# A change to a kernel

A Trainium2 kernel in raw Bass. Each change is traced through the code before it is run; then its result is given, and at the end why.

## The inputs

From the reference program:

~~~python
kernel_name = 'mk_metaformer_d2_conv_nchw1024_r4_6d2b71'
~~~

The reference program's inputs, by name, type and shape:

~~~text
x: float32 [16, 256, 16, 16]
L0_conv_conv_w: float32 [8, 8]
L0_conv_conv_b: float32 [8]
L0_conv_gn_w: float32 [8]
L0_conv_gn_b: float32 [8]
L0_ffn_gate_w: float32 [8, 256]
L0_ffn_w1: float32 [8, 512, 256]
L0_ffn_w2: float32 [8, 256, 512]
L0_ffn_w3: float32 [8, 512, 256]
L1_conv_weight: float32 [256, 256]
L1_conv_bias: float32 [256, 1]
L1_ffn_gate_w: float32 [256, 8]
L1_ffn_gate_b: float32 [8]
L1_ffn_w1: float32 [8, 256, 1024]
L1_ffn_b1: float32 [8, 1024]
L1_ffn_w2: float32 [8, 1024, 256]
L1_ffn_b2: float32 [8, 256]
~~~

## The kernel

This version passes the check below. Parts that the changes do not touch are left out, as marked.

~~~python
from contextlib import ExitStack
import concourse.bass as bass
from concourse import mybir
ALU = mybir.AluOpType
ACT = mybir.ActivationFunctionType
AX = mybir.AxisListType
F32 = mybir.dt.float32
F16 = mybir.dt.float16
I32 = mybir.dt.int32
U32 = mybir.dt.uint32
P = 128
NB, C, HW = 16, 256, 16
L = HW * HW
KC = C // P
HB = NB // 2
UT = L // P
NT = NB * UT
CG = 8
NG = P // CG
E = 8
FH = (512, 1024)
TILE = 256
TILES = (2 * NB * L + E * TILE) // TILE
GROUPS = TILES * TILE // P
XSCALE = 1024.0
BIG = 2.0 ** 14
def bass_metaformer(nc, x, conv_w, conv_b, gn_w, gn_b, gate0, w1, w2, w3, weight, bias,
                    gate1, gate1_b, v1, b1, v2, b2, out):
    ctx = ExitStack()
    with ctx:
        def sb(name, shape, dt=F32):
            return ctx.enter_context(nc.sbuf_tensor(name, shape, dt))
        def sem(name):
# ... lines 34 to 42 stand in the diff
        yb = bank[6]
        misc = bank[7]
        tok = sb("tok", [P, NT, C])
        region = sb("region", [P, 8192])
        wreg = sb("wreg", [P, 32768])
        line = region[:, 0:2048].rearrange("p (r k b l) -> p r k b l", r=2, k=KC, b=NB)
        sig = region[:, 2048:4096].rearrange("p (r k b l) -> p r k b l", r=2, k=KC, b=NB)
        rows = region[:, :].bitcast(F16).rearrange("p (t c) -> p t c", t=NT)
        gate_act = region[:, 0:2048].rearrange("p (h n) -> p h n", h=4)
# ... lines 52 to 60 stand in the diff
        w1_s = wreg[:, 0:8192].bitcast(F16).rearrange("p (e k s n) -> p e k s n", e=E, k=KC, s=2)
        w3_s = wreg[:, 8192:16384].bitcast(F16).rearrange("p (e k s n) -> p e k s n", e=E, k=KC, s=2)
        w2_s = wreg[:, 16384:24576].bitcast(F16).rearrange("p (e c s n) -> p e c s n", e=E, c=4, s=2)
        stage0 = wreg[:, 24576:30720].rearrange("p (j m n) -> p j m n", j=2, m=3)
        PIECES = 32
# ... lines 66 to 80 left out
        xn = sb("xn", [P, 2, UT, C])
        xt = sb("xt", [P, 2, KC, L])
        ident = sb("ident", [P, P])
# ... lines 84 to 89 left out
        st = st_lg[:, 0:NT * 6].rearrange("p (t s) -> p t s", s=6)
        tmp = st_lg[:, NT * 6:].rearrange("p (q t) -> p q t", q=4)
        logits = st_lg[:, 0:NT * E].rearrange("p (t e) -> p t e", e=E)
        st_gn = xt[:, 0].rearrange("p k n -> p (k n)")[:, 0:384].rearrange("p (n s) -> p n s", s=6)
        x_cols = xt[:].rearrange("p j k n -> p (j k n)").bitcast(F16).rearrange(
            "p (j r s k n) -> p j r s k n", j=2, r=2, s=2, k=KC)
# ... lines 96 to 104 stand in the diff
        xn_all, xt_all = (v.rearrange("p j a c -> p (j a c)") for v in (xn[:], xt[:]))
        hot_lane = xn_all[:, 0:8 * P // 2].bitcast(F16).rearrange("p (b n) -> p b n", n=P)
        by_choice = lambda v: v.rearrange("p (k t) -> p k t", k=2)
        slot_i, lane_i, group_i = (by_choice(xn_all[:, 512 + 64 * q:576 + 64 * q].bitcast(U32)) for q in range(3))
# ... lines 109 to 111 left out
        hot_one = xt_all[:, 8 * GROUPS:12 * GROUPS].bitcast(F16).rearrange("p (b n) -> p b n", n=GROUPS)
        pad_f, sum_f, to_f = (xn_all[:, 704 + GROUPS * q:704 + GROUPS * (q + 1)] for q in range(3))
        conv1_wt = sb("conv1_wt", [P, KC, C])
        gate_w = sb("gate_w", [P, 2, KC, E])
# ... lines 116 to 121 stand in the diff
        bounds = sb("bounds", [P, E + 1], I32)
        routed = sb("routed", [P, C])
        moves = routed[:, 0:2 * GROUPS + 12].bitcast(U32).rearrange("p (g m) -> p g m", m=2)
        before16 = routed[:, 2 * GROUPS + 12:2 * GROUPS + 12 + P // 2].bitcast(F16)
# ... lines 126 to 129 left out
        lane = sb("lane", [P, 3])
# ... lines 131 to 135 left out
        fac = [sb("fac", [P, 3, E]), next(own1).rearrange("p (m e) -> p m e", m=3)]
# ... lines 137 to 140 left out
        step = sem("vector_step")
        consts = sem("consts")
        params = sem("params")
        x_loaded = [sem(f"x_loaded_{q}") for q in range(4)]
        x_turned, x_copied = sem2("x_turned"), sem2("x_copied")
        stats = sem("stats")
        var_ready, sd_ready = sem("var_ready"), sem("sd_ready")
        norm_order = {0: 1, 4: 2, 1: 3, 2: 4, 3: 5}
        xn_ready, xn_turned, xt_ready, xt_used = sem2("xn_ready"), sem2("xn_turned"), sem2("xt_ready"), sem2("xt_used")
        bd_ready, lines_ready, gates_psum, sig_ready = sem("bd_ready"), sem("lines_ready"), sem("gates_psum"), sem("sig_ready")
        signed, pool_mid, gated_by_pool = sem("signed"), sem("pool_mid"), sem("gated_by_pool")
        gated_mid, gn_stats = sem("gated_mid"), sem("gn_stats")
        logit_ready, logit_turned, logit_sub, logit_exp = sem("logit_ready"), sem("logit_turned"), sem("logit_sub"), sem("logit_exp")
# ... lines 154 to 160 stand in the diff
                body(i)
        def image_rows(v):
            return v.rearrange("p (b h w) -> p b h w", b=NB, h=HW)
# ... lines 164 to 170 left out
        def free(eng, semaphore, count):
            if not isinstance(count, int) or count > 0:
                eng.wait_ge(semaphore, count)
        scratch = wreg[:, 32256:32768]
        nat_loaded, nat_turned, nat_copied, bias_loaded = sem("nat_loaded"), sem("nat_turned"), sem("nat_copied"), sem("bias_loaded")
        small_psum, small_ready = sem("small_psum"), sem("small_ready")
        gates_loaded = sem("gates_loaded")
        two = lambda name: [sem(f"{name}{f}") for f in range(2)]
        rows_hi, rows_ready = sem2("rows_hi"), sem2("rows_ready")
        logits_kept, exp_in, exp_out = sem2("logits_kept"), two("exp_in"), two("exp_out")
        hots_ready, counts_psum, moves_ready, rows_stored = two("hots_ready"), two("counts_psum"), two("moves_ready"), two("rows_stored")
# ... lines 182 to 190 stand in the diff
        sum_loaded, summed, peak1_ready = [sem(f"sum_loaded{j}") for j in range(3)], sem("summed"), sem("peak1_ready")
        v_loaded, pieces_passed = sem2("v_loaded"), sem("pieces_passed")
        stage_loaded = sem2("stage_loaded")
        w_scale, w_turned, w_hi, w_lo = two("w_scale"), sem("w_turned"), sem("w_hi"), sem("w_lo")
        before_again = sem("before_again")
        fac_ready = two("fac_ready")
        xr_loaded, xc_ready = ([two(f"{name}{r}_") for r in range(2)] for name in ("xr_loaded", "xc_ready"))
        z_ready, silu_done, hid_ready, hi_ready, lo_ready = two("z_ready"), two("silu_done"), sem("hid_ready"), two("hi_ready"), two("lo_ready")
        y_ready, y_copied, y_free = two("y_ready"), two("y_copied"), two("y_free")
        bias_added, conv_added = sem2("bias_added"), sem2("conv_added")
# ... lines 201 to 207 left out
        def _(sp):
            for q in range(4):
                sp.dma_start(x_in[:, 4 * q:4 * q + 4].rearrange("p b k n -> p (b k) n"),
                             x[4 * q:4 * q + 4].rearrange("b (k p) l -> p (b k) l", p=P)).then_inc(x_loaded[q], 16)
            sp.dma_start(conv1_nat, weight.rearrange("(q p) i -> p q i", p=P)).then_inc(nat_loaded, 16)
            sp.dma_start(gate0_nat, gate0).then_inc(nat_loaded, 16)
            sp.dma_start(b1_nat, b1.rearrange("e (c n) -> (e c) n", n=P)).then_inc(nat_loaded, 16)
            sp.dma_start(small8[:, 0:CG], conv_w.rearrange("o i -> i o"), allow_slow_non_contiguous=True).then_inc(params, 16)
            for c, v in enumerate((conv_b, gn_w, gn_b)):
                sp.dma_start(small8[:, CG + c:CG + c + 1], v.rearrange("(c a) -> c a", a=1)).then_inc(params, 16)
            sp.dma_start(gate_w[:, 1], gate1.rearrange("(k p) e -> p k e", p=P)).then_inc(gates_loaded, 16)
            def load_stage0(e, j, loaded):
                for m, w in enumerate((w1, w3)):
                    sp.dma_start(stage0[:, j, m].rearrange("p (c d) -> p c d", c=4),
                                 w[bass.ds(e, 1)].rearrange("a (c p) d -> p (a c) d", p=P)).then_inc(loaded[j], 16)
                sp.dma_start(stage0[:, j, 2].rearrange("p (c h) -> p c h", c=KC),
                             w2[bass.ds(e, 1)].rearrange("a (c p) h -> p (a c) h", p=P)).then_inc(loaded[j], 16)
# ... lines 225 to 239 stand in the diff
                free(sp, summed, n - 2)
                load_half(sp, sum_in[:, n % 3], n % 2, n // 2).then_inc(sum_loaded[n % 3], 16)
            with sp.Fori(0, HB // 2 - 1) as h:
                for j in range(2):
                    store_rows(0, 2 * h + j)
                    sp.wait_ge(peak_ready, 2 * h + j + 1)
# ... lines 246 to 251 stand in the diff
                for j in range(2):
                    sp.wait_ge(w_turned, 6 * (2 * i + j - 1))
                    load_stage0(2 * i + j, j, stage_loaded)
            def turn_rows(f, n):
                for r in range(2):
# ... lines 257 to 263 stand in the diff
                                 split_v[e, :, q * 2 * FH[1]:(q + 1) * 2 * FH[1]]).then_inc(v_loaded[e % 2], 16)
            def turn_tiles(f):
                sp.wait_ge(moves_ready[f], 1)
# ... lines 267 to 269 left out
                for e in range(E):
                    with sp.Fori(edges[e], edges[e + 1]) as n:
                        sp.wait_ge(z_ready[f], 4 * n + 4)
                        turn_rows(f, n + 2)
                    if f == 1 and e < E - 2:
                        with sp.Fori(edges[e + 1], edges[e + 1] + 1) as m:
                            sp.wait_ge(y_ready[1], m)
# ... lines 277 to 302 stand in the diff
            ones, wide_i = scratch[:, 0:P], scratch[:, 2 * P:3 * P].bitcast(I32)
            nc.gpsimd.memset(ones, 1.0).then_inc(consts, 1)
            nc.gpsimd.memset(ident[:], 0.0).then_inc(consts, 1)
# ... lines 306 to 310 left out
            nc.gpsimd.iota(int_e[:, 1, 1:3], [[P, 2]], base=(2 * NT + 1) * P, channel_multiplier=1).then_inc(consts, 1)
            pool.wait_ge(consts, 8)
            nc.gpsimd.tensor_copy(count16[:], wide_i).then_inc(consts, 1)
            nc.gpsimd.tensor_copy(lane[:], int_e[:, 1, 0:3]).then_inc(consts, 1)
# ... lines 315 to 328 left out
            nc.gpsimd.tensor_copy(ident16[:], ident[:]).then_inc(consts, 1)
# ... lines 330 to 334 left out
            for n, (r, k) in enumerate(((0, 0), (0, 1), (1, 1))):
# ... lines 336 to 339 left out
                gate_by_rows(nc.gpsimd, r, k).then_inc(pool_mid, 1)
                pool.wait_ge(pool_mid, n + 1)
                gate_by_columns(nc.gpsimd, r, k).then_inc(gated_by_pool, 1)
            def fetch(f, b, r, row_list):
                nc.gpsimd.indirect_dma_start(x_rows[:, b, r, :], None, rows_x[f],
                                             bass.IndirectOffsetOnAxis(ap=row_list, axis=0)
                                             ).then_inc(xr_loaded[r][f], 16)
            def after(n, waits):
                with pool.Fori(n, n + 1) as m:
                    waits(m)
# ... lines 350 to 352 left out
            def feed_experts(f):
                if f == 0:
                    pool.wait_ge(peak1_ready, 1)
                    nc.gpsimd.memset(piece_out[:, 2].rearrange("p m s n -> p (m s n)"), 0.0)
                    spread_peaks(1)
# ... lines 358 to 364 stand in the diff
                to, bias_of = ((gate_b[:], gate1_b), (b2_all, b2))[f]
                pool.dma_start(to, bias_of.partition_broadcast(P)).then_inc(y_free[f], 16)
                def put(n, copied):
                    pool.wait_ge(y_free[f], 32 * n + 16)
                    nc.gpsimd.tensor_copy(put_now[:], moves[:, bass.ds(2 * n, 2), 1]).then_inc(puts_copied[f], 1)
                    after(n, lambda m: pool.wait_ge(puts_copied[f], m + 1))
# ... lines 371 to 377 stand in the diff
                    nc.gpsimd.tensor_copy(fetch_now[:], moves[:, bass.ds(2 * n, 2), 0]).then_inc(fetches_copied[f], 1)
                    after(n, lambda m: pool.wait_ge(fetches_copied[f], m + 1))
# ... lines 380 to 387 stand in the diff
                with pool.Fori(0, total // 2) as p:
# ... lines 389 to 393 left out
                def all_done(m):
                    for r in range(2):
                        pool.wait_ge(xr_loaded[r][f], 16 * m + 48)
                    pool.wait_ge(y_free[f], 32 * m + 48)
# ... lines 398 to 415 left out
        def _(pe):
            def norm_turn(s, i, j):
                pe.wait_ge(xn_ready[j], HB * s + i + 1)
                free(pe, xt_ready[j], HB * s + i)
                to = turn[j][:].rearrange("p (k n) -> p k n", k=KC)
# ... lines 421 to 424 left out
            def turn_images(i):
                for j in range(2):
                    pe.wait_ge(x_loaded[i // 2], 16)
                    free(pe, x_copied[j], i)
                    to = turn[j][:].rearrange("p (h c) -> p h c", h=UT)
# ... lines 430 to 471 left out
            def turn_gated(i, j):
                pe.wait_ge(mix_out[j], i + 1)
                free(pe, mix_added[j], i)
                to = turn[j][:].rearrange("p (h c) -> p h c", h=UT)
# ... lines 476 to 536 left out
            def up(f, e, h, b):
                ws = (w1_s, w3_s) if f == 0 else (v_s,)
                for c in (2 * h, 2 * h + 1):
                    for m, w in enumerate(ws):
                        z, at = (zb[c], m) if f == 0 else (zb[h], c % 2)
                        to = z[:, at * TILE:(at + 1) * TILE]
# ... lines 543 to 609 left out
            for j in range(2):
                mix_channels(HB - 1, j)
# ... lines 612 to 628 stand in the diff
                act.wait_ge(var_ready, norm_order[s])
                r, v = (rstd[:], var[:]) if s < 4 else (rstd_gn, var_gn)
                act.activation(r, v, ACT.Sqrt).then_inc(sd_ready, 1)
            def copy_images(i):
                for j in range(2):
                    act.wait_ge(x_turned[j], i + 1)
                    act.activation(tok[:, bass.ds(4 * i + 2 * j, UT), :].rearrange("p h c -> p (h c)"),
                                   turn[j][:], ACT.Copy).then_inc(x_copied[j], 1)
            pairs(act, copy_images)
            act.wait_ge(nat_turned, 1)
            act.activation(conv1_wt[:].rearrange("p k c -> p (k c)"), zb[0][:], ACT.Copy).then_inc(nat_copied, 1)
            act.activation(gate_w[:, 0].rearrange("p k e -> p (k e)"), zb[1][:, 0:KC * E], ACT.Copy).then_inc(nat_copied, 1)
            act.activation(b1_t[:].rearrange("p e c -> p (e c)"), zb[1][:, 64:128], ACT.Copy).then_inc(nat_copied, 1)
# ... lines 642 to 675 left out
            def to_columns(s, i, j):
                act.wait_ge(xn_turned[j], HB * s + i + 1)
                free(act, xt_used[j], HB * (s - 1) + i)
                act.activation(xt[:, j].rearrange("p k n -> p (k n)"), turn[j][:], ACT.Copy).then_inc(xt_ready[j], 1)
            def route(f):
                deviation(2 * f + 1)
                def units(i):
                    for j in range(2):
                        act.wait_ge(xn_ready[j], HB * (2 * f + 1) + i + 1)
                        act.activation(rows[:, bass.ds(4 * i + 2 * j, UT), 0:C], xn[:, j], ACT.Copy, scale=XSCALE
                                       ).then_inc(rows_hi[j], 1)
                        to_columns(2 * f + 1, i, j)
# ... lines 688 to 693 stand in the diff
                        if b % 2 == 0:
                            act.activation(hot_group[:, b, 0], hot_one[:, b], ACT.Copy, scale=lane[:, 0:1])
                        act.activation(hot_group[:, b, 1], hot_one[:, b], ACT.Copy,
                                       scale=id_f[:, b % 2, bass.ds(4 * i + b // 2, 1)]).then_inc(ids_listed, 1)
# ... lines 698 to 705 left out
            def split_hi(n):
                with act.Fori(n, n + 1) as m:
                    act.wait_ge(piece_loaded, 32 * m + 32)
                for m in range(2):
                    act.activation(piece_out[:, bass.ds(n % 3, 1), m, 0].rearrange("p j n -> p (j n)"),
                                   piece_in[:, bass.ds(n % 2, 1), m].rearrange("p j n -> p (j n)"), ACT.Copy,
                                   scale=scl[1][:, bass.ds(n % PIECES // 4, 1), m:m + 1].rearrange("p a b -> p (a b)")
# ... lines 713 to 720 left out
            def experts(f, edges):
                halves = FH[f] // (2 * P)
                act.wait_ge(fac_ready[f], 1)
                for e in range(E):
                    with act.Fori(edges[e], edges[e + 1]) as n:
                        for h in range(halves):
                            if f == 0:
                                for c in (2 * h, 2 * h + 1):
                                    act.wait_ge(z_ready[0], 2 * halves * n + c + 1)
                                    act.activation(gate_act[:, h, (c % 2) * TILE:(c % 2 + 1) * TILE], zb[c][:, 0:TILE], ACT.Silu,
                                                   scale=fac[f][:, 0, e:e + 1]).then_inc(silu_done[f], 1)
# ... lines 732 to 741 left out
                        if f == 0:
                            split_hi(n)
# ... lines 744 to 751 stand in the diff
            edges = []
            for e in range(E):
                for q in range(6):
                    act.wait_ge(w_turned, 6 * e + q + 1)
                    m, k = divmod(q, 2)
                    to = (w1_s, w3_s)[m][:, e, k, 0, :] if m < 2 else w2_s[:, e, 2 * k:2 * k + 2, 0, :]
                    src = zb[q][:] if m < 2 else turn[k][:].rearrange("p (c n) -> p c n", c=2)
                    act.activation(to, src, ACT.Copy, scale=scl[0][:, e, m:m + 1]).then_inc(w_hi, 1)
# ... lines 760 to 768 left out
            with act.Fori(0, HB) as i:
                for j in range(2):
# ... lines 771 to 788 stand in the diff
            def chain(ins):
                done[0] += 1
                ins.then_inc(step, 1)
                dve.wait_ge(step, done[0])
            def deviations(s, count, eps):
# ... lines 794 to 801 left out
                dve.tensor_scalar(v, b[0], eps, None, ALU.add).then_inc(var_ready, 1)
# ... lines 803 to 934 left out
            def route(f):
# ... lines 936 to 942 left out
                def units(i, i_odd, before=None):
# ... lines 944 to 949 left out
                    for j in range(2):
                        dve.wait_ge(rows_hi[j], HB * f + i + 1)
                        at = rows[:, bass.ds(4 * i + 2 * j, UT), :]
# ... lines 953 to 983 left out
                dve.tensor_tensor(hots16[:], hot1, hot2, ALU.add).then_inc(hots_ready[f], 1)
                if f == 0:
                    chain(dve.tensor_tensor(red[:, 0, :], top[:, 0, :], top[:, 1, :], ALU.add))
# ... lines 987 to 995 stand in the diff
                chain(dve.memset(eq, 1.0))
                for e in range(E):
                    last = dve.tensor_tensor_scan(incl[:, :, e], eq[:, :, e], tot[:, :, e], 0.0, ALU.mult, ALU.add)
# ... lines 999 to 1024 left out
                def lists(i):
                    for b in range(8):
                        q, k = divmod(b, 2)
                        at = lambda v: v[:, k, bass.ds(4 * i + q, 1)]
# ... lines 1029 to 1034 left out
                        dve.tensor_scalar(hot_one[:, b], count16[:, 0:GROUPS], at(group_f), None, ALU.is_equal).then_inc(listed, 1)
# ... lines 1036 to 1039 left out
                for h in range(2):
                    chain(dve.tensor_scalar(by_half(pad_f, h), by_half(id_sum, h), 0.0, lane[:, 1 + h:2 + h],
                                            ALU.is_equal, ALU.mult))
# ... lines 1043 to 1052 stand in the diff
                dve.wait_ge(peak_spread[f], 1)
                chain(dve.tensor_scalar(at(pw).bitcast(U32), at(peak_all).bitcast(U32), 0x7F800000, None, ALU.bitwise_and))
                chain(dve.tensor_scalar(at(pw), at(pw), 2.0 ** -40, None, ALU.max))
                chain(dve.reciprocal(at(inv), at(pw)))
                dve.tensor_scalar(at(scl), at(inv), BIG, None, ALU.mult).then_inc(w_scale[f], 1)
                dve.wait_ge(w_scale[f], 1)
            def peaks1():
                dve.wait_ge(summed, 2 * PIECES)
                dve.tensor_reduce(peak[1][:, :, 2], b1_t[:], AX.X, ALU.max, apply_absolute_value=True)
                dve.tensor_reduce(peak[1][:, :, 0:2].rearrange("p e m -> p m e"),
                                  sum_piece.rearrange("p m (e q) -> p m e q", e=E), AX.X, ALU.max).then_inc(peak1_ready, 1)
# ... lines 1064 to 1072 left out
            def lows0(e):
                for q in range(6):
                    m, k = divmod(q, 2)
                    dve.wait_ge(w_hi, 6 * e + q + 1)
                    if m < 2:
                        to, hi = ((w1_s, w3_s)[m][:, e, k, s_, :] for s_ in (1, 0))
                        src = zb[q][:]
                    else:
                        to, hi = (w2_s[:, e, 2 * k:2 * k + 2, s_, :] for s_ in (1, 0))
                        src = turn[k][:].rearrange("p (c n) -> p c n", c=2)
                    dve.scalar_tensor_tensor(to, src, scl[0][:, e, m:m + 1], hi, ALU.mult, ALU.subtract).then_inc(w_lo, 1)
            def factors(f):
# ... lines 1085 to 1090 left out
                else:
                    chain(dve.tensor_scalar(fac[f][:, 0], p[0], 2.0 ** -24, None, ALU.mult))
                    chain(dve.scalar_tensor_tensor(per_e[:, 0], p[2], 2.0 ** -8, p[0], ALU.mult, ALU.max))
                    chain(dve.reciprocal(per_e[:, 1], per_e[:, 0]))
                    chain(dve.tensor_scalar(fac[f][:, 1], per_e[:, 1], 2.0 ** 5, None, ALU.mult))
# ... lines 1096 to 1105 stand in the diff
                            to_hi, to_lo = (v[:, 2 * h:2 * h + 2].rearrange("p c n -> p (c n)") for v in (hid_hi, hid_lo))
                            if f == 0:
# ... lines 1108 to 1122 left out
                        if f == 1:
                            dve.wait_ge(y_ready[f], n + 1)
# ... lines 1125 to 1147 stand in the diff
            scales(1)
            edge = lambda e: dve.value_load(bounds[0:1, e:e + 1], min_val=0, max_val=TILES)
# ... lines 1150 to 1153 left out
            edges.append(edge(E))
            dve.wait_ge(w_lo, 6 * E)
# ... lines 1156 to 1172 stand in the diff
                for j in range(2):
                    dve.wait_ge(xt_used[j], HB + i + 1)
                    dve.wait_ge(bias_added[j], i + 1)
                    t = tok[:, bass.ds(4 * i + 2 * j, UT), :].rearrange("p h c -> p (h c)")
                    dve.tensor_tensor(t, t, zb[j][:], ALU.add).then_inc(conv_added[j], 1)
# ... lines 1178 to 1186 left out
            add_mixed(HB - 1)
# ... lines 1188 to 1198 stand in the diff
def kernel(**inputs):
# ... lines 1200 to 1216 left out
~~~

## The check

Each version is built for the chip and then run in the instruction-level simulator with its race detector on. The run must end, and the outputs must be finite and agree with the reference within bounds. A version can fail by a data race, a semaphore race, a deadlock, NaN or inf, wrong values, a read of memory that it has not written, or a refusal by the build. The simulator fills memory that was never written with NaN and refuses most reads of bytes that still belong to an earlier tile. The race detector takes semaphore waits and drains, with what follows from them, as order. Queue order serves between TensorE's matmuls and transposes, except in the row-tile case below; on another engine it does not order a compute instruction's write after an earlier compute instruction's read, whatever the distance. It also counts as data races, when nothing orders them, two engines on one PSUM bank and 32-partition quadrant, reads included; two matmuls from different row tiles of one tiling mode into one bank and quadrant; and two Pool instructions in which different Q7 cores both read or both write the same 16 partitions, the cores being counted from each operand's start partition. A wait on an engine's compute instruction covers its earlier compute instructions. Most reads of SBUF or PSUM bytes last written under another tensor's name are refused, padding included.

## Change 1, to the kernel above

~~~diff
--- before.py
+++ after.py
@@ -34,9 +34,9 @@
             return ctx.enter_context(nc.semaphore(name))
         def sem2(name):
             return [sem(f"{name}_{j}") for j in range(2)]
-        rows_x = [nc.dram_tensor(f"rows_x{f}", (NT * P, 2 * C), F16, kind="Internal").ap() for f in range(2)]
+        rows_x = [nc.dram_tensor(f"rows_x{f}", (NT * P, 2 * C + 8), F16, kind="Internal").ap() for f in range(2)]
         split_v = nc.dram_tensor("split_v", (E, P, 8 * FH[1]), F16, kind="Internal").ap()
-        rows_y = [nc.dram_tensor(f"rows_y{f}", ((2 * NT + 2) * P, C), F32, kind="Internal").ap() for f in range(2)]
+        rows_y = [nc.dram_tensor(f"rows_y{f}", ((NT + 2) * P, C), F32, kind="Internal").ap() for f in range(2)]
         bank = [ctx.enter_context(nc.psum_tensor(f"bank{n}", [P, 512], F32)) for n in range(8)]
         turn = bank[0:2]
         zb = bank[2:6]
@@ -52,9 +52,14 @@
         hid_hi = region[:, 2048:3072].bitcast(F16).rearrange("p (c n) -> p c n", n=TILE)
         hid_lo = region[:, 3072:4096].bitcast(F16).rearrange("p (c n) -> p c n", n=TILE)
         hid = region[:, 6144:7168].rearrange("p (h n) -> p h n", h=2)
-        b2_all = region[:, 5632:7680].rearrange("p (e c) -> p e c", e=E)
-        x_rows = region[:, 4096:5120].bitcast(F16).rearrange("p (j g c) -> p j g c", j=2, g=2)
-        y_rows = region[:, 5120:5632].rearrange("p (g c) -> p g c", g=2)
+        b2_all = region[:, 5648:7696].rearrange("p (e c) -> p e c", e=E)
+        x_rows = region[:, 4096:5136].bitcast(F16).rearrange("p (j g c) -> p j g c", j=2, g=2)
+        x_weights = region[:, 4096:5136].rearrange("p (j g c) -> p j g c", j=2, g=2)[:, :, :, C:C + 2]
+        y_rows = region[:, 5136:5648].rearrange("p (g c) -> p g c", g=2)
+        choice = region[:, 7696:7696 + 2 * GROUPS + 4].rearrange("p (n k) -> p n k", k=2)
+        weighed = region[:, 7864:7872].rearrange("p (j g k) -> p j g k", j=2, g=2)
+        weights = region[:, 7872:7876].rearrange("p (j g) -> p j g", j=2)
+        factors_y = region[:, 7876:7880].rearrange("p (j g) -> p j g", j=2)
         g = wreg[:, 0:8192].rearrange("p (k n) -> p k n", k=KC)
         gated = wreg[:, 8192:24576].rearrange("p (r k n) -> p r k n", r=2, k=KC)
         x_in = wreg[:, 16384:24576].rearrange("p (b k n) -> p b k n", b=NB, k=KC)
@@ -96,9 +101,6 @@
         conv1_nat = xn[:, 0].rearrange("p a c -> p (a c)").rearrange("p (q i) -> p q i", q=KC)
         gate0_nat = xt[0:E, 1].rearrange("p k n -> p (k n)")[:, 0:C]
         b1_nat = xt[0:64, 1].rearrange("p k n -> p (k n)")[:, C:C + P]
-        gath0 = [[xn[:, 0], xn[:, 1], xt[:, 0], xt[:, 1]],
-                 [wreg[:, 14336 + 512 * n:14848 + 512 * n].rearrange("p (a c) -> p a c", a=2) for n in range(4)]]
-        gath1 = [wreg[:, 512 * n:512 * n + 512].rearrange("p (a c) -> p a c", a=2) for n in range(4)]
         quart = [v[:, j, h] for v in (xn, xt) for j in range(2) for h in range(2)]
         ex, hot1, hot2, eq, slot_f, incl, tot = (q.rearrange("p (t e) -> p t e", e=E) for q in quart[1:])
         hots16 = quart[0][:, 0:NT * E // 2].bitcast(F16).rearrange("p (t e) -> p t e", e=E)
@@ -116,6 +118,7 @@
         gate_b = sb("gate_b", [P, E])
         rank = sb("rank", [P, E])
         top = sb("top", [P, 4, NT])
+        tok_w = top[:, 2:4, :].rearrange("p k t -> p (k t)").rearrange("p (t k) -> p t k", k=2)
         red = sb("red", [P, 2, NT])
         per_e = sb("per_e", [P, 4, E])
         int_e = sb("int_e", [P, 2, E], I32)
@@ -154,7 +157,7 @@
         soft_ready, soft_turned, shift_ready, shift_psum = sem("soft_ready"), sem("soft_turned"), sem("shift_ready"), sem("shift_psum")
         mix_ready, mix_psum, mix_sig, mix_out = sem2("mix_ready"), sem2("mix_psum"), sem2("mix_sig"), sem2("mix_out")
         mix_turned, mix_added = sem2("mix_turned"), sem2("mix_added")
-        fin_turned, fin_copied, fin_stored = sem2("fin_turned"), sem2("fin_copied"), sem2("fin_stored")
+        fin_turned, fin_copied, fin_stored = sem("fin_turned"), sem("fin_copied"), [sem(f"fin_stored_{n}") for n in range(4)]
         def pairs(eng, body, first=0):
             body(first)
             with eng.Fori(first + 1, HB) as i:
@@ -182,9 +185,10 @@
         listed, list_taken = sem("listed"), sem("list_taken")
         fetches_copied, puts_copied = two("fetches_copied"), two("puts_copied")
         ids_listed = sem("ids_listed")
-        y_used = [sem(f"y_used_{n}") for n in range(4)]
-        y_gathered = [[sem(f"y_gathered_{n}") for n in range(4)], x_loaded]
-        y_half = two("y_half")
+        tok_loaded = [[sem(f"tok_loaded_{n}") for n in range(4)], x_loaded]
+        y_half = sem("y_half")
+        weights_kept, weighed_ready, weights_ready, factors_y_ready = (two("weights_kept"), two("weighed_ready"),
+                                                                       two("weights_ready"), sem("factors_y_ready"))
         peak_ready, peak_spread = sem("peak_ready"), two("peak_spread")
         scan0_loaded = sem2("scan0_loaded")
         piece_loaded, piece_hi, piece_lo, piece_stored = sem("piece_loaded"), sem("piece_hi"), sem("piece_lo"), sem("piece_stored")
@@ -225,15 +229,19 @@
             def store_rows(f, i):
                 for j in range(2):
                     sp.wait_ge(rows_ready[j], HB * f + i + 1)
-                sp.dma_start(rows_x[f][bass.ds(i * 4 * P, 4 * P)].rearrange("(t p) c -> p t c", p=P),
+                at = bass.ds(i * 4 * P, 4 * P)
+                sp.dma_start(rows_x[f][at, 0:2 * C].rearrange("(t p) c -> p t c", p=P),
                              rows[:, bass.ds(4 * i, 4), :]).then_inc(rows_stored[f], 16)
-            def load_outputs(f, i, side=0):
-                by_token = rows_y[f][0:2 * NT * P].rearrange("(k t p) c -> p k t c", k=2, p=P)
-                for q in range(4):
-                    free(sp, y_used[q], HB * f + i - (1 - f))
-                    sp.dma_start((gath0[side], gath1)[f][q],
-                                 by_token[:, :, bass.ds(4 * i + q, 1), :].rearrange("p k t c -> p (k t) c")
-                                 ).then_inc(y_gathered[side][q], 16)
+                sp.dma_start(rows_y[f][at].rearrange("(t p) c -> p t c", p=P),
+                             tok[:, bass.ds(4 * i, 4), :]).then_inc(rows_stored[f], 16)
+            def store_spare(f):
+                sp.dma_start(rows_y[f][NT * P:].rearrange("(t p) c -> p t c", p=P), tok[:, 0:2, :]).then_inc(rows_stored[f], 16)
+            def load_tokens(f):
+                for i in range(HB):
+                    if i >= 4:
+                        sp.wait_ge(tok_loaded[f][i % 4], 16 + 16 * f)
+                    sp.dma_start(tok[:, 4 * i:4 * i + 4, :], rows_y[f][i * 4 * P:(i + 1) * 4 * P].rearrange("(t p) c -> p t c", p=P)
+                                 ).then_inc(tok_loaded[f][i % 4], 16)
             for j in range(2):
                 load_stage0(j, j, scan0_loaded)
             for n in range(2 * PIECES):
@@ -246,6 +254,8 @@
                     load_stage0(2 * h + j + 2, j, scan0_loaded)
             for j in range(2):
                 store_rows(0, HB - 2 + j)
+                if j:
+                    store_spare(0)
                 sp.wait_ge(peak_ready, E - 1 + j)
                 load_stage0(j, j, stage_loaded)
             with sp.Fori(1, E // 2) as i:
@@ -257,7 +267,7 @@
                     free(sp, xc_ready[r][f], 16 * n)
                     sp.wait_ge(xr_loaded[r][f], 16 * (n + 1))
                     to = x_cols[:, bass.ds(n % 2, 1), r].rearrange("p j s k n -> p (j s k) n")
-                    sp.dma_start_transpose(to, x_rows[:, bass.ds(n % 2, 1), r].rearrange("p j c -> p (j c)")).then_inc(xc_ready[r][f], 16)
+                    sp.dma_start_transpose(to, x_rows[:, bass.ds(n % 2, 1), r, 0:2 * C].rearrange("p j c -> p (j c)")).then_inc(xc_ready[r][f], 16)
             def load_v(e):
                 for q in range(4):
                     sp.dma_start(v_s[:, e % 2, q].rearrange("p m s n -> p (m s n)"),
@@ -277,26 +287,26 @@
                         load_v(e + 2)
                 return edges[E]
             total = turn_tiles(0)
+            even = total // 2 * 2
+            for waited, each, more in ((y_free[0], 32, 48), (xr_loaded[0][0], 16, 48), (xr_loaded[1][0], 16, 48)):
+                with sp.Fori(even, even + 1) as m:
+                    sp.wait_ge(waited, each * m + more)
+            load_tokens(0)
             for waited, each, more in ((piece_loaded, 32, 32), (piece_stored, 16, 16), (xc_ready[0][0], 16, 32),
                                        (xc_ready[1][0], 16, 32)):
                 with sp.Fori(total, total + 1) as m:
                     sp.wait_ge(waited, each * m + more)
-            even = total // 2 * 2
-            for waited, each, more in ((xr_loaded[0][0], 16, 48), (xr_loaded[1][0], 16, 48), (y_free[0], 32, 48)):
-                with sp.Fori(even, even + 1) as m:
-                    sp.wait_ge(waited, each * m + more)
             sp.dma_start(bias_rows[:], bias.rearrange("c a -> (c a)").partition_broadcast(P)).then_inc(bias_loaded, 16)
-            for i in range(HB):
-                load_outputs(0, i, i % 2)
             for e in range(2):
                 load_v(e)
             with sp.Fori(0, HB) as i:
                 store_rows(1, i)
+            store_spare(1)
             total = turn_tiles(1)
             for r in range(2):
                 sp.wait_ge(xc_ready[r][1], 16 * total + 32)
             sp.wait_ge(y_free[1], total // 2 * 64 + 48)
-            pairs(sp, lambda i: load_outputs(1, i))
+            load_tokens(1)
         CONSTS = 17
         @block.gpsimd
         def _(pool):
@@ -358,7 +368,8 @@
                     pool.wait_ge(peak_ready, E)
                     spread_peaks(0)
                 pool.wait_ge(moves_ready[f], 1)
-                pool.wait_ge(rows_stored[f], 16 * HB)
+                pool.wait_ge(rows_stored[f], 32 * HB + 16)
+                pool.wait_ge(weights_kept[f], 17)
                 for r in range(2):
                     fetch(f, 0, r, first_rows[:, r:r + 1])
                 total = pool.value_load(bounds[0:1, E:E + 1], min_val=E, max_val=TILES)
@@ -371,7 +382,7 @@
                     after(copied, lambda m: pool.wait_ge(y_copied[f], m))
                     for g_ in range(2):
                         nc.gpsimd.indirect_dma_start(rows_y[f], bass.IndirectOffsetOnAxis(ap=put_now[:, g_:g_ + 1], axis=0),
-                                                     y_rows[:, g_, :], None).then_inc(y_free[f], 16)
+                                                     y_rows[:, g_, :], None, compute_op=ALU.add).then_inc(y_free[f], 16)
                 def fetch_next(n, b):
                     for r in range(2):
                         pool.wait_ge(xr_loaded[r][f], 16 * n + 16)
@@ -380,8 +391,10 @@
                     for r in range(2):
                         if isinstance(n, int):
                             free(pool, xc_ready[r][f], 16 * n)
+                            free(pool, weights_ready[f], n)
                         else:
                             after(n, lambda m: pool.wait_ge(xc_ready[r][f], 16 * m))
+                            after(n, lambda m: pool.wait_ge(weights_ready[f], m))
                         fetch(f, b, r, fetch_now[:, r:r + 1])
                 fetch_next(0, 1)
                 fetch_next(1, 0)
@@ -612,17 +625,14 @@
             pe.wait_ge(gates_loaded, 16)
             routing(1)
             experts(1, [edge(e) for e in range(E + 1)])
-            def turn_result(i):
-                for j in range(2):
+            for u in range(NB):
+                pe.wait_ge(tok_loaded[1][u // 2 % 4], 32 + 16 * (u // 8))
+                free(pe, fin_copied, u - 1)
+                to = turn[u % 2][:].rearrange("p (k n) -> p k n", k=KC)
+                for k in range(KC):
                     for h in range(UT):
-                        pe.wait_ge(y_used[2 * j + h], HB + i + 1)
-                    free(pe, fin_copied[j], i)
-                    to = turn[j][:].rearrange("p (k n) -> p k n", k=KC)
-                    for k in range(KC):
-                        for h in range(UT):
-                            last = pe.transpose(to[:, k, h * P:(h + 1) * P], xn[:, j, h, k * P:(k + 1) * P], ident[:])
-                    last.then_inc(fin_turned[j], 1)
-            pairs(pe, turn_result)
+                        last = pe.transpose(to[:, k, h * P:(h + 1) * P], tok[:, 2 * u + h, k * P:(k + 1) * P], ident[:])
+                last.then_inc(fin_turned, 1)
         @block.scalar
         def _(act):
             def deviation(s):
@@ -688,6 +698,9 @@
                 pairs(act, units)
                 act.wait_ge(exp_in[f], 1)
                 act.activation(ex, logits, ACT.Exp).then_inc(exp_out[f], 1)
+                act.wait_ge(weights_kept[f], 1)
+                act.dma_start(rows_x[f].rearrange("(t p) c -> p t c", p=P)[:, :, 2 * C:2 * C + 4], top[:].bitcast(F16)[:, 2:4, :].rearrange("p k t -> p (k t)").rearrange("p (t k) -> p t k", k=4)
+                              ).then_inc(weights_kept[f], 16)
                 with act.Fori(0, HB) as i:
                     for b in range(8):
                         act.wait_ge(listed, 8 * HB * f + 8 * i + b + 1)
@@ -744,8 +757,18 @@
                             move_pieces(n)
                             act.wait_ge(y_ready[f], n + 1)
                             act.wait_ge(y_free[f], 32 * n + 16)
-                            act.activation(y_rows.rearrange("p g c -> p (g c)"), yb[:], ACT.Copy, scale=fac[f][:, 2, e:e + 1]
-                                           ).then_inc(y_copied[f], 1)
+                            act.wait_ge(factors_y_ready, n + 1)
+                            for g_ in range(2):
+                                last = act.activation(y_rows[:, g_, :], yb[:, g_ * C:(g_ + 1) * C], ACT.Copy,
+                                                      scale=factors_y[:, bass.ds(n % 2, 1), g_:g_ + 1].rearrange("p a b -> p (a b)"))
+                            last.then_inc(y_copied[f], 1)
+                        else:
+                            act.wait_ge(y_half, n + 1)
+                            act.wait_ge(weights_ready[f], n + 1)
+                            for g_ in range(2):
+                                last = act.activation(y_rows[:, g_, :], y_rows[:, g_, :], ACT.Copy,
+                                                      scale=weights[:, bass.ds(n % 2, 1), g_:g_ + 1].rearrange("p a b -> p (a b)"))
+                            last.then_inc(y_copied[f], 1)
             route(0)
             act.wait_ge(w_scale[0], 1)
             edge = lambda e: act.value_load(bounds[0:1, e:e + 1], min_val=0, max_val=TILES)
@@ -771,18 +794,16 @@
                     to_columns(2, i, j)
             route(1)
             experts(1, [edge(e) for e in range(E + 1)])
-            def store_result(i):
-                for j in range(2):
-                    act.wait_ge(fin_turned[j], i + 1)
-                    free(act, fin_stored[j], 16 * i)
-                    act.activation(xt[:, j].rearrange("p k n -> p (k n)"), turn[j][:], ACT.Copy).then_inc(fin_copied[j], 1)
-                for j in range(2):
-                    act.wait_ge(fin_copied[j], i + 1)
-                    act.dma_start(out[bass.ds(2 * i + j, 1)].rearrange("a (k p) l -> p (a k) l", p=P), xt[:, j]
-                                  ).then_inc(fin_stored[j], 16)
-            pairs(act, store_result)
-            for j in range(2):
-                act.wait_ge(fin_stored[j], 16 * HB)
+            for u in range(NB):
+                to = (xt, xn)[u % 4 // 2][:, u % 2].rearrange("p a b -> p (a b)")
+                act.wait_ge(fin_turned, u + 1)
+                free(act, fin_stored[u % 4], u // 4 * 16)
+                act.activation(to, turn[u % 2][:], ACT.Copy).then_inc(fin_copied, 1)
+                act.wait_ge(fin_copied, u + 1)
+                act.dma_start(out[u:u + 1].rearrange("a (k p) l -> p (a k) l", p=P), to.rearrange("p (k n) -> p k n", k=KC)
+                              ).then_inc(fin_stored[u % 4], 16)
+            for n in range(4):
+                act.wait_ge(fin_stored[n], 16 * NB // 4)
         @block.vector
         def _(dve):
             done = [0]
@@ -987,9 +1008,10 @@
                     chain(dve.tensor_scalar(red[:, 0, :], red[:, 0, :], 1e-8, None, ALU.add))
                     chain(dve.reciprocal(red[:, 1, :], red[:, 0, :]))
                     for k in range(2):
-                        chain(dve.tensor_tensor(top[:, 2 + k, :], top[:, k, :], red[:, 1, :], ALU.mult))
+                        last = dve.tensor_tensor(tok_w[:, :, k], top[:, k, :], red[:, 1, :], ALU.mult)
                 else:
-                    chain(dve.tensor_copy(top[:, 2:4, :], top[:, 0:2, :]))
+                    last = dve.tensor_copy(tok_w.rearrange("p t k -> p k t"), top[:, 0:2, :])
+                last.then_inc(weights_kept[f], 1)
                 dve.wait_ge(counts_psum[f], 1)
                 pre = misc[:, 0:NT * E].rearrange("p (t e) -> p t e", e=E)
                 chain(dve.tensor_copy(tot, misc[:, NT * E:2 * NT * E].rearrange("p (t e) -> p t e", e=E)))
@@ -1043,10 +1065,15 @@
                 chain(dve.scalar_tensor_tensor(sum_f, id_sum, float(P), pad_f, ALU.mult, ALU.add))
                 chain(dve.tensor_tensor(pad_f, sum_f, lane_sum, ALU.add))
                 chain(dve.tensor_scalar(to_f, pad_f, -float(P), None, ALU.add))
-                chain(dve.tensor_copy(moves[:, 0:GROUPS, 1], to_f))
+                dve.wait_ge(rows_stored[f], 32 * HB + 16)
+                chain(dve.memset(choice, 0.0))
+                for k, op in enumerate((ALU.is_lt, ALU.is_ge)):
+                    chain(dve.tensor_scalar(choice[:, 0:GROUPS, k], to_f, float(NT * P), None, op))
+                chain(dve.scalar_tensor_tensor(pad_f, choice[:, 0:GROUPS, 1], -float(NT * P), to_f, ALU.mult, ALU.add))
+                chain(dve.tensor_copy(moves[:, 0:GROUPS, 1], pad_f))
                 chain(dve.tensor_scalar(moves[:, 0:GROUPS - 2, 0], moves[:, 2:GROUPS, 1], NT * P - 1, None, ALU.bitwise_and))
                 chain(dve.memset(moves[:, GROUPS - 2:GROUPS + 6, 0], 0))
-                chain(dve.tensor_scalar(moves[:, GROUPS:GROUPS + 2, 1], lane[:, 1:3], -float(P), None, ALU.add))
+                chain(dve.tensor_scalar(moves[:, GROUPS:GROUPS + 2, 1], lane[:, 1:3], -float((NT + 1) * P), None, ALU.add))
                 dve.tensor_scalar(first_rows[:], moves[:, 0:2, 1], NT * P - 1, None, ALU.bitwise_and).then_inc(moves_ready[f], 1)
             def scales(f):
                 at = lambda v: v[f][:].rearrange("p e m -> p (e m)")
@@ -1096,10 +1123,25 @@
                     last = dve.scalar_tensor_tensor(fac[f][:, 2], per_e[:, 0], 2.0 ** -19, p[1], ALU.mult, ALU.mult)
                 last.then_inc(fac_ready[f], 1)
                 dve.wait_ge(fac_ready[f], 1)
+            def pick_weights(f, n):
+                for r in range(2):
+                    dve.wait_ge(xr_loaded[r][f], 16 * n + 16)
+                side = n if isinstance(n, int) else n % 2
+                one = lambda v: v[:, bass.ds(side, 1)]
+                dve.tensor_tensor(one(weighed), one(x_weights), choice[:, bass.ds(2 * n, 2), :].rearrange("p (j g) k -> p j g k", j=1),
+                                  ALU.mult).then_inc(weighed_ready[f], 1)
+                dve.wait_ge(weighed_ready[f], n + 1)
+                dve.tensor_reduce(one(weights), one(weighed), AX.X, ALU.add).then_inc(weights_ready[f], 1)
             def experts(f, edges):
                 halves = FH[f] // (2 * P)
+                dve.wait_ge(y_free[f], 16)
+                pick_weights(f, 0)
                 for e in range(E):
                     with dve.Fori(edges[e], edges[e + 1]) as n:
+                        if f == 0:
+                            dve.wait_ge(weights_ready[f], n + 1)
+                            dve.tensor_scalar(factors_y[:, bass.ds(n % 2, 1), :], weights[:, bass.ds(n % 2, 1), :],
+                                              fac[f][:, 2, e:e + 1], None, ALU.mult).then_inc(factors_y_ready, 1)
                         for h in range(halves):
                             if f == 1:
                                 dve.wait_ge(silu_done[f], halves * n + h + 1)
@@ -1125,23 +1167,12 @@
                             dve.wait_ge(y_free[f], 32 * n + 16)
                             dve.scalar_tensor_tensor(y_rows, yb[:].rearrange("p (g c) -> p g c", g=2), fac[f][:, 2, e:e + 1],
                                                      b2_all[:, e].unsqueeze(1).to_broadcast([P, 2, C]), ALU.mult, ALU.add
-                                                     ).then_inc(y_copied[f], 1)
+                                                     ).then_inc(y_half, 1)
+                        else:
+                            dve.wait_ge(y_free[f], 32 * n + 16)
+                        pick_weights(f, n + 1)
                         if f == 0:
                             split_lo(n)
-            def combine(f, i, j, to, side=0):
-                row = lambda t: tok[:, bass.ds(t, 1), :].rearrange("p a c -> p (a c)")
-                y = lambda q: (gath0[side], gath1)[f][q]
-                w = lambda t, k: top[:, 2 + k, bass.ds(t, 1)]
-                for q in (2 * j, 2 * j + 1):
-                    t = 4 * i + q
-                    dve.wait_ge(y_gathered[side][q], 8 * (i - side) + 16 + 16 * side if f == 0 else 8 * HB + 16 * (i + 1))
-                    dve.scalar_tensor_tensor(row(t), y(q)[:, 0], w(t, 0), row(t), ALU.mult, ALU.add).then_inc(y_half[f], 1)
-                for h in range(UT):
-                    q = 2 * j + h
-                    t = 4 * i + q
-                    dve.wait_ge(y_half[f], t + 1)
-                    dve.scalar_tensor_tensor(row(t) if to is None else to[:, h], y(q)[:, 1], w(t, 1), row(t),
-                                             ALU.mult, ALU.add).then_inc(y_used[q], 1)
             peaks1()
             route(0)
             scales(0)
@@ -1156,17 +1187,12 @@
             for f in range(2):
                 factors(f)
             experts(0, edges)
-            def combine_tiles(i, side):
-                for j in range(2):
-                    combine(0, i, j, None, side)
+            with dve.Fori(0, 2) as i:
                 for q in range(4):
-                    dve.wait_ge(y_used[q], i + 1)
-                    t = 4 * i + q
-                    dve.bn_stats(st[:, bass.ds(t, 1), :].rearrange("p a b -> p (a b)"),
-                                 tok[:, bass.ds(t, 1), :].rearrange("p a b -> p (a b)")).then_inc(stats, 1)
-            with dve.Fori(0, E // 2) as h:
-                for side in range(2):
-                    combine_tiles(2 * h + side, side)
+                    dve.wait_ge(tok_loaded[0][q], 16 * i + 16)
+                    for h in range(4):
+                        dve.bn_stats(st[:, bass.ds(16 * i + 4 * q + h, 1), :].rearrange("p a b -> p (a b)"),
+                                     tok[:, bass.ds(16 * i + 4 * q + h, 1), :].rearrange("p a b -> p (a b)")).then_inc(stats, 1)
             dve.wait_ge(stats, NT * 3)
             deviations(2, C, 1e-6)
             def add_mixed(i):
@@ -1188,11 +1214,6 @@
             dve.wait_ge(stats, NT * 4)
             route(1)
             experts(1, [edge(e) for e in range(E + 1)])
-            def final_units(i):
-                for j in range(2):
-                    free(dve, fin_turned[j], i)
-                    combine(1, i, j, xn[:, j])
-            pairs(dve, final_units)
 _INS = ["x", "L0_conv_conv_w", "L0_conv_conv_b", "L0_conv_gn_w", "L0_conv_gn_b", "L0_ffn_gate_w", "L0_ffn_w1",
         "L0_ffn_w2", "L0_ffn_w3", "L1_conv_weight", "L1_conv_bias", "L1_ffn_gate_w", "L1_ffn_gate_b", "L1_ffn_w1",
         "L1_ffn_b1", "L1_ffn_w2", "L1_ffn_b2"]
~~~

### Trace

1. The hunks, in order:
 - rows_x is widened to 2C+8 and rows_y shrunk to (NT+2)*P rows. x_rows, y_rows and b2_all are re-laid, with new views `choice`, `weighed`, `weights`, `factors_y`.
 - gath0/gath1 go, and `tok_w` is a view of top.
 - fin and tok_loaded semaphores are redefined, with new weight semaphores.
 - SP: tok is stored into rows_y, plus spare rows; `load_tokens` replaces `load_outputs` and is issued before some drain waits; the transpose source is sliced.
 - Pool: new waits and an accumulating scatter.
 - PE and ACT: a new result tail, an ACT DMA of weights, and ACT scaling of y.
 - DVE: weights kept, `choice`, `pick_weights`, bn_stats after loading; the combine is removed.

2. Layout. TILES = (8192+2048)/256 = 40, so GROUPS = 80. x_rows is 1040 words, equal to 2*2*520 halves. y_rows ends at 5648, b2_all at 7696, and choice at 7696+164 = 7860. weighed runs 7864..7872, weights to 7876, factors_y to 7880. Nothing among the live new views overlaps. `C:C+2` in words is halves 512..515, where the ACT DMA writes `2 * C:2 * C + 4`.

3. Scatter indices. Padding lanes carry 2*NT*P+p or (2*NT+1)*P+p after `-float(P)`. Subtracting NT*P gives NT*P+p or (NT+1)*P+p, the last rows of the new rows_y. The tail constant `-(NT+1)*P` gives the same. Do duplicates occur inside one accumulate? A group holds one expert, a token picks an expert once, and spare rows differ by lane. The two DMAs of a tile use the same expert and separate spare halves. The next put waits `y_free >= 32n+16`, so all earlier adds have landed. That meets the Trainium skill's DMA page on accumulates.

4. Initialization. Each store trip now adds 32 and the spare store 16: 32*8+16 = 272, which Pool and DVE both await. DVE's `memset(choice)` overwrites rows only after that wait. weights_kept reaches 1 then 17, and Pool waits 17. Row halves 516..519 are written by nobody, yet the fetch copies them; the transpose takes 0..511 and DVE 512..515, so no compute reads them. Whether a copy alone is refused is not printed.

5. Weight pipeline. pick 0 runs after y_free 16 and xr_loaded 16. In trip n, pick n+1 writes slot (n+1)%2 after y_free 32n+16, hence after y_copied n, so ACT's read in tile n-1 is over. Fetch n+1 reuses slot (n-1)%2 and waits weights_ready n, which is pick n-1. At n = 39, pick 40 reads choice groups 80..81, zeroed by the memset. factors_y slot n%2 was last read in tile n-2, covered by trip n-1's y_free wait. No cycle: fetch 2 needs weights_ready 1, and pick 0 needs only the earlier bias DMA and fetch 0.

6. f=1 values. DVE writes y_rows, y_half reaches n+1, ACT scales in place and increments y_copied. Only ACT increments it now, so the scatter sees scaled rows. The scale is a [P,1] word operand, legal on ACT.

7. Result tail. Load i uses semaphore i%4. For f=0, DVE trip i waits 16i+16 for tiles 16i+4q..+3, matching load 4i+q. For f=1, u=0 waits 32 and u=8 waits 48 on x_loaded[0], which began at 16. `fin_copied >= u-1` frees turn[u%2] from u-2. fin_stored[u%4] ends at 64. bn_stats makes 32 increments, as NT requires. These close.

8. The moved drain at f=0. SP turns tiles 0..total+1, because each trip calls `turn_rows(f, n + 2)`. Transposes total and total+1 write halves of x_cols, which is xt, and have no tile to consume them. Previously SP waited `xc_ready` at 16*total+32 before `load_outputs`; DVE's y_gathered waits passed that order into bn_stats and the norm. Now, of these drain waits, only those on y_free and xr_loaded come before `load_tokens(0)`, and the xc_ready ones come after it.

9. Do other waits cover those transposes? Take total = 36. xr_loaded at 16*36+48 covers fetches 0..38. Fetch 38 waited for xc_ready 16*37, transposes 0..36. Transpose 37 writes x_cols slot 1 and no such wait reaches it. With total = 37, even = 36: fetches end at 38 again, and transposes 37 and 38 are uncovered. xr_loaded shows that the source arrived, not that the transpose wrote. The DMA page of the Trainium skill says that only the full completion semaphore shows landed data.

10. Who touches xt next? Once DVE has tok_loaded, `deviations(2, ...)` runs and norm 2 follows. PE turns xn after xn_ready; ACT's `to_columns(2, i, j)` waits xn_turned and, at i = 0, an xt_used count from an earlier norm, then writes `xt[:, j]`. ACT's write to xt[:, 1] overlaps x_cols slot 1. The chain is puts, tok loads, bn_stats, norm, turn, copy; none of the printed links passes the later xc_ready wait. SP's bias_rows load does follow it, but the printed DVE wait on `bias_added` is in add_mixed, after xt was used for that unit. ACT's lines 760 to 768, PE's tile loop and the norm body are left out; a wait there is not assumed.

11. Alignment. x_rows' r stride is 1040 bytes, 16 past a multiple of 32, and the DMA page asks 32-byte SBUF alignment for transposes. The destination x_cols keeps its layout; whether the builder tests the source is not printed, so this stays a lesser risk.

12. Arithmetic, counts and slot reuse close. The strongest forecast is an unordered pair on xt: the last prefetched SP transposes against ACT's norm 2 copies, since the token loads overtake the xc_ready waits. The alignment and unwritten padding halves rank below it, and hidden waits could still rescue it.

Verdict before the run: it fails with a data race (chance of passing: 40 in 100).

### Result

The version produced NaN or inf.

~~~text
NonfiniteError: top has 257 nan elements, 1.568603515625%
~~~

## Trying a fix

The total behind the message is 257 / 0.01568603515625 = 16384. The ACT DMA reads `top[:].bitcast(F16)[:, 2:4, :]`, which is 128 * 2 * 64 = 16384 halves. The fp32 weights need not be bad: half of those elements are low mantissa halves, and about 1 in 32 of such bit patterns has an all-ones F16 exponent, so about 256 read as NaN. The new weights DMA set this off. `fetch` has the same slip: it gathers the words as F16 from `rows_x`, together with halves 516 to 519, which nobody writes (step 4 saw those). A repair can carry mixed rows as raw integer words on both sides and fetch only written bytes. Declaring `rows_x` as U32 with C+2 words covers row store, weights and fetch without a cast. The SBUF stride of 260 words stays.

~~~diff
--- before.py
+++ after.py
@@ -35,5 +35,5 @@
         def sem2(name):
             return [sem(f"{name}_{j}") for j in range(2)]
-        rows_x = [nc.dram_tensor(f"rows_x{f}", (NT * P, 2 * C + 8), F16, kind="Internal").ap() for f in range(2)]
+        rows_x = [nc.dram_tensor(f"rows_x{f}", (NT * P, C + 2), U32, kind="Internal").ap() for f in range(2)]
         split_v = nc.dram_tensor("split_v", (E, P, 8 * FH[1]), F16, kind="Internal").ap()
         rows_y = [nc.dram_tensor(f"rows_y{f}", ((NT + 2) * P, C), F32, kind="Internal").ap() for f in range(2)]
@@ -56,4 +56,6 @@
         x_rows = region[:, 4096:5136].bitcast(F16).rearrange("p (j g c) -> p j g c", j=2, g=2)
         x_weights = region[:, 4096:5136].rearrange("p (j g c) -> p j g c", j=2, g=2)[:, :, :, C:C + 2]
+        x_words = region[:, 4096:5136].bitcast(U32).rearrange("p (j g c) -> p j g c", j=2, g=2)
+        row_words = region[:, :].bitcast(U32).rearrange("p (t c) -> p t c", t=NT)
         y_rows = region[:, 5136:5648].rearrange("p (g c) -> p g c", g=2)
         choice = region[:, 7696:7696 + 2 * GROUPS + 4].rearrange("p (n k) -> p n k", k=2)
@@ -231,6 +233,6 @@
                     sp.wait_ge(rows_ready[j], HB * f + i + 1)
                 at = bass.ds(i * 4 * P, 4 * P)
-                sp.dma_start(rows_x[f][at, 0:2 * C].rearrange("(t p) c -> p t c", p=P),
-                             rows[:, bass.ds(4 * i, 4), :]).then_inc(rows_stored[f], 16)
+                sp.dma_start(rows_x[f][at, 0:C].rearrange("(t p) c -> p t c", p=P),
+                             row_words[:, bass.ds(4 * i, 4), :]).then_inc(rows_stored[f], 16)
                 sp.dma_start(rows_y[f][at].rearrange("(t p) c -> p t c", p=P),
                              tok[:, bass.ds(4 * i, 4), :]).then_inc(rows_stored[f], 16)
@@ -352,5 +354,5 @@
                 gate_by_columns(nc.gpsimd, r, k).then_inc(gated_by_pool, 1)
             def fetch(f, b, r, row_list):
-                nc.gpsimd.indirect_dma_start(x_rows[:, b, r, :], None, rows_x[f],
+                nc.gpsimd.indirect_dma_start(x_words[:, b, r, 0:C + 2], None, rows_x[f],
                                              bass.IndirectOffsetOnAxis(ap=row_list, axis=0)
                                              ).then_inc(xr_loaded[r][f], 16)
@@ -700,5 +702,5 @@
                 act.activation(ex, logits, ACT.Exp).then_inc(exp_out[f], 1)
                 act.wait_ge(weights_kept[f], 1)
-                act.dma_start(rows_x[f].rearrange("(t p) c -> p t c", p=P)[:, :, 2 * C:2 * C + 4], top[:].bitcast(F16)[:, 2:4, :].rearrange("p k t -> p (k t)").rearrange("p (t k) -> p t k", k=4)
+                act.dma_start(rows_x[f].rearrange("(t p) c -> p t c", p=P)[:, :, C:C + 2], top[:].bitcast(U32)[:, 2:4, :].rearrange("p k t -> p (k t)").rearrange("p (t k) -> p t k", k=2)
                               ).then_inc(weights_kept[f], 16)
                 with act.Fori(0, HB) as i:
~~~

Integer words have no NaN, and all 258 words of each row are written before Pool's waits. The transposes still read the first 512 halves as F16, and DVE reads words 256 and 257 as fp32. Counts and SBUF space stay as they were. The new risk is the builder's handling of U32 row DMAs. The larger one is a fault behind this one: the unordered xt writes of steps 8 to 10 or the transpose stride of step 11. Chance of passing: 66 in 100.

The patched version passed the check.

The run confirms that the rows move as U32 words without a finding; the patched version was not run on a chip. For the weights the patch only quiets the check, since the same bytes travel as before. It adds no wait and gives up only the four spare halves per row, whose removal no run tested alone. The `xt` race and the transpose stride, which the forecast feared, raised nothing. No further place shows the slip.

## Why change 1 failed

The rule, read from the message, is that the simulator tests the elements of a DMA source for finiteness in the dtype of the view, whatever the words mean underneath. Before the change `rows_x` held only real fp16 values, and the weights stayed in `top` as fp32 for the combine.

On a chip this F16-to-F16 copy moves bytes (the Trainium skill's DMA page lists memcpy as the default and a cast where dtypes differ or the destination is float32r), so this failure is one of the checker only. Whether the unwritten halves would have been refused is not run.

The trace in hindsight. Step 4 is where the fault was missed, though its counts hold. Its last sentence is too soft: the check lists a read of memory that the version has not written as a failure, and it names no exception for a copy. It counted `weights_kept` and the halves of each row, and step 2 noted where the ACT DMA writes, but neither asked what fp32 bits look like as fp16. The printed `.bitcast(F16)` on an fp32 tile was enough to raise that question.

Step 9 is false for total = 37: `turn_rows` makes SP wait for `xc_ready` at `16 * n` before it issues transpose n, so transpose 37 has landed before transpose 38 is issued, and only the last one, 38, is not covered by an `xc_ready` wait ahead of `load_tokens(0)`. Steps 8 to 10 forecast a race on `xt`. The patched version keeps the same `load_tokens(0)` order, and the check raised nothing. Step 12 and the verdict took the printed links as enough for a race, and that forecast was wrong.

Step 11's 1040-byte stride is also in the patched version. The check accepted it, while the Trainium skill's DMA page asks for 32-byte alignment; the chip is not run. Step 4's unwritten halves are gone from the DRAM rows and from the fetch.

To carry over. When a DMA moves words through a view of another float dtype, such as fp32 words in fp16 rows, check the view's dtype on every hop: low halves read as fp16 can hold NaN patterns that a finiteness check reports, while an integer view has none. Check too that every padding element the copy reads is written.
